# Direction of the shifted reads in the circular shift-and-gate stage of the macaron kernel

A Trainium2 kernel in Tile, reviewed for correctness before it was run.

## The reference

~~~python
import numpy as np
import jax
import jax.numpy as jnp
def _softmax(x, axis=-1):
    return jax.nn.softmax(x, axis=axis)
def _gelu(x):
    return jax.nn.gelu(x, approximate=True)
def _silu(x):
    return jax.nn.silu(x)
def _sigmoid(x):
    return jax.nn.sigmoid(x)
def _layernorm(x, axis=-1, eps=1e-05):
    m = jnp.mean(x, axis=axis, keepdims=True)
    v = jnp.var(x, axis=axis, keepdims=True)
    return (x - m) / jnp.sqrt(v + eps)
def _scatter_add(tgt, idx, src, axis=0):
    return tgt.at[idx].add(src)
def _segment_sum(src, seg, n):
    return jax.ops.segment_sum(src, seg, n)
kernel_name = 'mk_macaron_d2_jaxref_r8_f4e529'
def setup_inputs(seed: int=0):
    np.random.seed(seed)
    _w = jnp.asarray
    def _L0_attn_setup():
        import math
        import jax, jax.numpy as jnp
        import numpy as np
        D_MODEL = 128
        N_HEADS = 16
        D_K = D_MODEL // N_HEADS
        D_C = 32
        B, S = (2, 256)
        key = jax.random.key(seed)
        ks = jax.random.split(key, 7)
        sd = lambda fan_in: 1.0 / math.sqrt(fan_in)
        return {'x': jax.random.normal(ks[0], (B, S, D_MODEL), dtype=jnp.float32), 'W_dq': jax.random.uniform(ks[1], (D_MODEL, D_C), minval=-sd(D_MODEL), maxval=sd(D_MODEL), dtype=jnp.float32), 'W_uq': jax.random.uniform(ks[2], (D_C, N_HEADS * D_K), minval=-sd(D_C), maxval=sd(D_C), dtype=jnp.float32), 'W_dkv': jax.random.uniform(ks[3], (D_MODEL, D_C), minval=-sd(D_MODEL), maxval=sd(D_MODEL), dtype=jnp.float32), 'W_uk': jax.random.uniform(ks[4], (D_C, N_HEADS * D_K), minval=-sd(D_C), maxval=sd(D_C), dtype=jnp.float32), 'W_uv': jax.random.uniform(ks[5], (D_C, N_HEADS * D_K), minval=-sd(D_C), maxval=sd(D_C), dtype=jnp.float32), 'W_o': jax.random.uniform(ks[6], (N_HEADS * D_K, D_MODEL), minval=-sd(N_HEADS * D_K), maxval=sd(N_HEADS * D_K), dtype=jnp.float32)}
    _L0_attn_in = _L0_attn_setup()
    def _L0_ffn_setup():
        import jax, jax.numpy as jnp
        import numpy as np
        DIM = 128
        HID = 352
        E = 8
        TOP_K = 2
        EPS = 1e-06
        def _rmsnorm(x, w):
            var = jnp.mean(jnp.square(x), axis=-1, keepdims=True)
            return x * jax.lax.rsqrt(var + EPS) * w
        key = jax.random.key(seed)
        ks = jax.random.split(key, 5)
        x = jax.random.normal(ks[0], (4, 256, DIM), dtype=jnp.float32)
        norm_weight = jnp.ones((DIM,), dtype=jnp.float32)
        router_weight = jax.random.normal(ks[1], (E, DIM), dtype=jnp.float32) * 0.02
        gate_up_weight = jax.random.normal(ks[2], (E, 2 * HID, DIM), dtype=jnp.float32) * (0.02 / np.sqrt(E))
        down_weight = jax.random.normal(ks[3], (E, DIM, HID), dtype=jnp.float32) * (0.02 / np.sqrt(E))
        residual_alpha = jnp.float32(1.0)
        return {'x': x, 'norm_weight': norm_weight, 'router_weight': router_weight, 'gate_up_weight': gate_up_weight, 'down_weight': down_weight, 'residual_alpha': residual_alpha}
    _L0_ffn_in = _L0_ffn_setup()
    def _L1_attn_setup():
        import jax, jax.numpy as jnp
        import numpy as np
        SHIFTS = (-32, -16, -4, -1, 1, 4, 16, 32)
        LN_EPS = 1e-05
        key = jax.random.key(seed)
        k_x, k_g, k_v, k_gm, k_bt = jax.random.split(key, 5)
        B, L, D = (4, 512, 128)
        n = len(SHIFTS) + 1
        scale = 1.0 / np.sqrt(D)
        x = jax.random.normal(k_x, (B, L, D), dtype=jnp.float32)
        gate_W = jax.random.normal(k_g, (n * D, D), dtype=jnp.float32) * scale
        value_W = jax.random.normal(k_v, (D, D), dtype=jnp.float32) * scale
        gamma = jnp.ones((D,), dtype=jnp.float32)
        beta = jnp.zeros((D,), dtype=jnp.float32)
        return {'x': x, 'gate_W': gate_W, 'value_W': value_W, 'gamma': gamma, 'beta': beta}
    _L1_attn_in = _L1_attn_setup()
    def _L1_ffn_setup():
        import jax, jax.numpy as jnp
        import numpy as np
        DIM = 128
        def _reference_tuple_inner(x, W_r, W_k, W_v, mu_r, mu_k):
            B, T, C = x.shape
            x_prev = jnp.concatenate([jnp.zeros((B, 1, C), x.dtype), x[:, :-1, :]], axis=1)
            xr = mu_r * x + (1.0 - mu_r) * x_prev
            xk = mu_k * x + (1.0 - mu_k) * x_prev
            r = jax.nn.sigmoid(jnp.einsum('btc,dc->btd', xr, W_r))
            k = jnp.einsum('btc,dc->btd', xk, W_k)
            k_act = jnp.square(jax.nn.relu(k))
            out = r * jnp.einsum('btc,dc->btd', k_act, W_v)
            new_state = x[:, -1, :]
            return (out, new_state)
        key = jax.random.key(seed)
        ks = jax.random.split(key, 6)
        B, T, C = (8, 256, DIM)
        x = jax.random.normal(ks[0], (B, T, C), dtype=jnp.float32)
        s = 1.0 / np.sqrt(C)
        W_r = jax.random.uniform(ks[1], (C, C), jnp.float32, -s, s)
        W_k = jax.random.uniform(ks[2], (C, C), jnp.float32, -s, s)
        W_v = jax.random.uniform(ks[3], (C, C), jnp.float32, -s, s)
        mu_r = jax.random.uniform(ks[4], (C,), jnp.float32)
        mu_k = jax.random.uniform(ks[5], (C,), jnp.float32)
        return {'x': x, 'W_r': W_r, 'W_k': W_k, 'W_v': W_v, 'mu_r': mu_r, 'mu_k': mu_k}
    _L1_ffn_in = _L1_ffn_setup()
    _d = {'L0_attn_x': _L0_attn_in['x'], 'L0_attn_W_dq': _L0_attn_in['W_dq'], 'L0_attn_W_uq': _L0_attn_in['W_uq'], 'L0_attn_W_dkv': _L0_attn_in['W_dkv'], 'L0_attn_W_uk': _L0_attn_in['W_uk'], 'L0_attn_W_uv': _L0_attn_in['W_uv'], 'L0_attn_W_o': _L0_attn_in['W_o'], 'L0_ffn_norm_weight': _L0_ffn_in['norm_weight'], 'L0_ffn_router_weight': _L0_ffn_in['router_weight'], 'L0_ffn_gate_up_weight': _L0_ffn_in['gate_up_weight'], 'L0_ffn_down_weight': _L0_ffn_in['down_weight'], 'L0_ffn_residual_alpha': _L0_ffn_in['residual_alpha'], 'L1_attn_gate_W': _L1_attn_in['gate_W'], 'L1_attn_value_W': _L1_attn_in['value_W'], 'L1_attn_gamma': _L1_attn_in['gamma'], 'L1_attn_beta': _L1_attn_in['beta'], 'L1_ffn_W_r': _L1_ffn_in['W_r'], 'L1_ffn_W_k': _L1_ffn_in['W_k'], 'L1_ffn_W_v': _L1_ffn_in['W_v'], 'L1_ffn_mu_r': _L1_ffn_in['mu_r'], 'L1_ffn_mu_k': _L1_ffn_in['mu_k']}
    _x0 = _d['L0_attn_x']
    _d['L0_attn_x'] = jax.random.normal(jax.random.fold_in(jax.random.key(seed), 1), (8, 256, 128), dtype=_x0.dtype)
    del _x0
    return _d
def reference(L0_attn_x, L0_attn_W_dq, L0_attn_W_uq, L0_attn_W_dkv, L0_attn_W_uk, L0_attn_W_uv, L0_attn_W_o, L0_ffn_norm_weight, L0_ffn_router_weight, L0_ffn_gate_up_weight, L0_ffn_down_weight, L0_ffn_residual_alpha, L1_attn_gate_W, L1_attn_value_W, L1_attn_gamma, L1_attn_beta, L1_ffn_W_r, L1_ffn_W_k, L1_ffn_W_v, L1_ffn_mu_r, L1_ffn_mu_k):
    def _L0_attn_ref(x, W_dq, W_uq, W_dkv, W_uk, W_uv, W_o):
        import math
        import jax, jax.numpy as jnp
        import numpy as np
        D_MODEL = 128
        N_HEADS = 16
        D_K = D_MODEL // N_HEADS
        D_C = 32
        B, S = (2, 256)
        Bx, Sx, _ = x.shape
        c_q = x @ W_dq
        Q = (c_q @ W_uq).reshape(Bx, Sx, N_HEADS, D_K)
        c_kv = x @ W_dkv
        K = (c_kv @ W_uk).reshape(Bx, Sx, N_HEADS, D_K)
        V = (c_kv @ W_uv).reshape(Bx, Sx, N_HEADS, D_K)
        scores = jnp.einsum('bqhd,bkhd->bhqk', Q, K) / math.sqrt(D_K)
        causal = jnp.tril(jnp.ones((Sx, Sx), dtype=bool))
        scores = jnp.where(causal, scores, -jnp.inf)
        attn = jax.nn.softmax(scores, axis=-1)
        out = jnp.einsum('bhqk,bkhd->bqhd', attn, V).reshape(Bx, Sx, N_HEADS * D_K)
        return out @ W_o
    def _L0_ffn_ref(x, norm_weight, router_weight, gate_up_weight, down_weight, residual_alpha):
        import jax, jax.numpy as jnp
        import numpy as np
        DIM = 128
        HID = 352
        E = 8
        TOP_K = 2
        EPS = 1e-06
        def _rmsnorm(x, w):
            var = jnp.mean(jnp.square(x), axis=-1, keepdims=True)
            return x * jax.lax.rsqrt(var + EPS) * w
        normed = _rmsnorm(x, norm_weight)
        logits = jnp.einsum('bsd,ed->bse', normed, router_weight)
        probs = jax.nn.softmax(logits, axis=-1)
        topk_w, topk_idx = jax.lax.top_k(probs, TOP_K)
        topk_w = topk_w / jnp.sum(topk_w, axis=-1, keepdims=True)
        combine = jnp.sum(jax.nn.one_hot(topk_idx, E, dtype=normed.dtype) * topk_w[..., None], axis=-2)
        moe_out = jnp.zeros_like(x)
        for e in range(E):
            gu = jnp.einsum('bsd,hd->bsh', normed, gate_up_weight[e])
            gate, up = (gu[..., :HID], gu[..., HID:])
            hidden = jax.nn.silu(gate) * up
            out_e = jnp.einsum('bsh,dh->bsd', hidden, down_weight[e])
            moe_out = moe_out + combine[..., e, None] * out_e
        alpha = jnp.clip(residual_alpha, -0.5, 2.0)
        return x + alpha * moe_out
    def _L1_attn_ref(x, gate_W, value_W, gamma, beta):
        import jax, jax.numpy as jnp
        import numpy as np
        SHIFTS = (-32, -16, -4, -1, 1, 4, 16, 32)
        LN_EPS = 1e-05
        B, L, D = x.shape
        n = len(SHIFTS) + 1
        v = jnp.einsum('bld,ed->ble', x, value_W)
        stacked = jnp.stack([v] + [jnp.roll(v, -s, axis=1) for s in SHIFTS], axis=2)
        gates = jax.nn.sigmoid(jnp.einsum('bld,ed->ble', x, gate_W))
        gates = gates.reshape(B, L, n, D)
        out = jnp.sum(stacked * gates, axis=2)
        mu = jnp.mean(out, axis=-1, keepdims=True)
        var = jnp.mean(jnp.square(out - mu), axis=-1, keepdims=True)
        return (out - mu) * jax.lax.rsqrt(var + LN_EPS) * gamma + beta
    def _L1_ffn_ref(x, W_r, W_k, W_v, mu_r, mu_k):
        import jax, jax.numpy as jnp
        import numpy as np
        DIM = 128
        def _reference_tuple_inner(x, W_r, W_k, W_v, mu_r, mu_k):
            B, T, C = x.shape
            x_prev = jnp.concatenate([jnp.zeros((B, 1, C), x.dtype), x[:, :-1, :]], axis=1)
            xr = mu_r * x + (1.0 - mu_r) * x_prev
            xk = mu_k * x + (1.0 - mu_k) * x_prev
            r = jax.nn.sigmoid(jnp.einsum('btc,dc->btd', xr, W_r))
            k = jnp.einsum('btc,dc->btd', xk, W_k)
            k_act = jnp.square(jax.nn.relu(k))
            out = r * jnp.einsum('btc,dc->btd', k_act, W_v)
            new_state = x[:, -1, :]
            return (out, new_state)
        return _reference_tuple_inner(x, W_r, W_k, W_v, mu_r, mu_k)[0]
    x = L0_attn_x
    x = x + 0.5 * _L0_ffn_ref(_layernorm(x, axis=-1), L0_ffn_norm_weight, L0_ffn_router_weight, L0_ffn_gate_up_weight, L0_ffn_down_weight, L0_ffn_residual_alpha)
    x = x + _L0_attn_ref(_layernorm(x, axis=-1), L0_attn_W_dq, L0_attn_W_uq, L0_attn_W_dkv, L0_attn_W_uk, L0_attn_W_uv, L0_attn_W_o)
    x = x + 0.5 * _L0_ffn_ref(_layernorm(x, axis=-1), L0_ffn_norm_weight, L0_ffn_router_weight, L0_ffn_gate_up_weight, L0_ffn_down_weight, L0_ffn_residual_alpha)
    x = x + 0.5 * _L1_ffn_ref(_layernorm(x, axis=-1), L1_ffn_W_r, L1_ffn_W_k, L1_ffn_W_v, L1_ffn_mu_r, L1_ffn_mu_k)
    x = x + _L1_attn_ref(_layernorm(x, axis=-1), L1_attn_gate_W, L1_attn_value_W, L1_attn_gamma, L1_attn_beta)
    x = x + 0.5 * _L1_ffn_ref(_layernorm(x, axis=-1), L1_ffn_W_r, L1_ffn_W_k, L1_ffn_W_v, L1_ffn_mu_r, L1_ffn_mu_k)
    return x
~~~

## The kernel before

This version gave wrong values:

~~~text
output 0 (8, 256, 128): relative error 2.327e-01 (under 2e-2 is asked for); farthest at (1, 80, 93): 4.086520671844482 for 0.22093628346920013
~~~

~~~python
from contextlib import ExitStack
import concourse.bass as bass
import concourse.tile as tile
from concourse import mybir
from concourse.masks import make_identity
from concourse._compat import with_exitstack
F32 = mybir.dt.float32
BF16 = mybir.dt.bfloat16
AF = mybir.ActivationFunctionType
ALU = mybir.AluOpType
AX = mybir.AxisListType
PSUM = bass.MemoryType.PSUM
P = 128
NG = 4
GT = 4
S = 256
E = 8
HID = 352
CH = ((0, 128), (128, 128), (256, 96))
NH = 16
DK = 8
DC = 32
SHIFTS = (0, -32, -16, -4, -1, 1, 4, 16, 32)
PAD = 32
NEG = -1e30
LN_EPS = 1e-5
RMS_EPS = 1e-6
@with_exitstack
def tile_macaron(ctx: ExitStack, tc: tile.TileContext, a: dict, out: bass.AP):
    nc = tc.nc
    const = ctx.enter_context(tc.tile_pool(name="const", bufs=1))
    wk = ctx.enter_context(tc.tile_pool(name="wk", bufs=2))
    ps_tp = ctx.enter_context(tc.tile_pool(name="ps_tp", bufs=2, space=PSUM))
    def ctile(name, shape, dtype=F32):
        return const.tile(shape, dtype, tag=name, name=name)
    x = [ctile(f"x{g}", [P, GT, P]) for g in range(NG)]
    xv = a["x"].rearrange("(g t p) d -> g p t d", p=P, t=GT)
    nc.sync.dma_start(out=x[0], in_=xv[0])
    norm_w = ctile("norm_w", [P, 1])
    nc.scalar.dma_start(out=norm_w, in_=a["norm_w"])
    router = ctile("router", [P, E])
    nc.scalar.dma_start(out=router, in_=a["routerT"])
    ha = ctile("ha", [P, 1])
    nc.scalar.dma_start(out=ha, in_=a["alpha"].partition_broadcast(P))
    gu = [ctile(f"gu{e}", [P, 2 * HID]) for e in range(E)]
    dw = [ctile(f"dw{e}", [P, len(CH), P]) for e in range(E)]
    for e in range(E):
        nc.sync.dma_start(out=gu[e], in_=a["guT"][e])
        nc.scalar.dma_start(
            out=dw[e][:, 0:2, :], in_=a["dwT"][e, 0:256, :].rearrange("(c p) d -> p c d", p=P)
        )
        nc.scalar.dma_start(out=dw[e][0:96, 2, :], in_=a["dwT"][e, 256:352, :])
        if e < NG - 1:
            nc.sync.dma_start(out=x[e + 1], in_=xv[e + 1])
    wd = ctile("wd", [P, 2 * DC])
    nc.sync.dma_start(out=wd[:, 0:DC], in_=a["W_dq"])
    nc.sync.dma_start(out=wd[:, DC : 2 * DC], in_=a["W_dkv"])
    wu = ctile("wu", [2 * DC, P])
    nc.sync.dma_start(out=wu[0:DC, :], in_=a["W_uq"])
    nc.sync.dma_start(out=wu[DC : 2 * DC, :], in_=a["W_uk"])
    wuv = ctile("wuv", [2 * DC, P])
    nc.sync.dma_start(out=wuv[DC : 2 * DC, :], in_=a["W_uv"])
    wo = ctile("wo", [P, P])
    nc.sync.dma_start(out=wo, in_=a["W_o"])
    wr = ctile("wr", [P, P])
    nc.sync.dma_start(out=wr, in_=a["WrT"])
    wkk = ctile("wkk", [P, P])
    nc.sync.dma_start(out=wkk, in_=a["WkT"])
    wv = ctile("wv", [P, P])
    nc.sync.dma_start(out=wv, in_=a["WvT"])
    mu_r = ctile("mu_r", [P, 1])
    nc.sync.dma_start(out=mu_r, in_=a["mu_r"])
    mu_k = ctile("mu_k", [P, 1])
    nc.sync.dma_start(out=mu_k, in_=a["mu_k"])
    vw = ctile("vw", [P, P])
    nc.sync.dma_start(out=vw, in_=a["valueT"])
    gw = ctile("gw", [P, len(SHIFTS) * P])
    nc.sync.dma_start(out=gw, in_=a["gateT"])
    gamma = ctile("gamma", [P, P])
    nc.sync.dma_start(out=gamma, in_=a["gamma"].partition_broadcast(P))
    beta = ctile("beta", [P, P])
    nc.sync.dma_start(out=beta, in_=a["beta"].partition_broadcast(P))
    ident = ctile("ident", [P, P])
    make_identity(nc, ident)
    ident_b = ctile("ident_b", [P, P], BF16)
    nc.vector.tensor_copy(ident_b, ident)
    lower = ctile("lower", [P, E, E])
    nc.gpsimd.memset(lower, 1.0)
    nc.gpsimd.affine_select(
        out=lower, in_=lower, compare_op=ALU.is_gt, fill=0.0, base=0,
        pattern=[[1, E], [-1, E]], channel_multiplier=0,
    )
    mask_q = ctile("mask_q", [P, 4, P], BF16)
    nc.gpsimd.memset(mask_q, 0.0)
    nc.gpsimd.affine_select(
        out=mask_q, in_=mask_q, compare_op=ALU.is_ge, fill=NEG, base=0,
        pattern=[[0, 4], [-1, P]], channel_multiplier=1,
    )
    mask_k = ctile("mask_k", [P, 4, P], BF16)
    nc.gpsimd.memset(mask_k, 0.0)
    nc.gpsimd.affine_select(
        out=mask_k, in_=mask_k, compare_op=ALU.is_ge, fill=NEG, base=0,
        pattern=[[0, 4], [1, P]], channel_multiplier=-1,
    )
    onerow = ctile("onerow", [P, 1])
    nc.vector.tensor_reduce(
        out=onerow, in_=ident.rearrange("p (j r) -> p j r", r=32)[:, :, DK], axis=AX.X, op=ALU.add
    )
    nc.vector.tensor_scalar(ha, ha, -0.5, 2.0, ALU.max, ALU.min)
    nc.vector.tensor_scalar(ha, ha, 0.5, None, ALU.mult)
    wup = ctile("wup", [2 * DC, NH, 32])
    nc.gpsimd.memset(wup, 0.0)
    nc.vector.tensor_copy(wup[:, :, 0:DK], wu.rearrange("p (h d) -> p h d", d=DK))
    mpad = [[ctile(f"mpad{b}{q}", [P, 4, 4, 32]) for q in range(2)] for b in range(2)]
    for row in mpad:
        for m in row:
            nc.gpsimd.memset(m, 0.0)
    def stats(src, moe=False):
        st = wk.tile([P, GT, 6], F32, tag="st", name="st", bufs=3)
        mv = wk.tile([P, GT, 2], F32, tag="mv", name="mv", bufs=3)
        for t in range(GT):
            nc.vector.bn_stats(st[:, t, :], src[:, t, :])
        for t in range(GT):
            nc.vector.bn_aggr(mv[:, t, :], st[:, t, :])
        n = 2 if moe else 1
        vv = wk.tile([P, n, GT], F32, tag=f"vv{n}", name="vv", bufs=3)
        nc.vector.tensor_scalar(vv[:, 0, :], mv[:, :, 1], LN_EPS, None, ALU.add)
        if moe:
            nc.vector.tensor_scalar(
                vv[:, 1, :], mv[:, :, 1], 1.0 + RMS_EPS, LN_EPS * RMS_EPS, ALU.mult, ALU.add
            )
        sd = wk.tile([P, n, GT], F32, tag=f"sd{n}", name="sd", bufs=3)
        nc.scalar.activation(sd, vv, AF.Sqrt)
        rs = wk.tile([P, n, GT], F32, tag=f"rs{n}", name="rs", bufs=3)
        nc.vector.reciprocal(rs, sd)
        return mv, rs
    def normalise(dst, src, mv, rs, k=0):
        for t in range(GT):
            nc.vector.tensor_scalar(
                dst[:, t, :], src[:, t, :], mv[:, t, 0:1], rs[:, k, t : t + 1],
                ALU.subtract, ALU.mult,
            )
    def transposed(src, n=GT):
        pt = ps_tp.tile([P, GT, P], F32, tag="tp", name="pt")
        for t in range(n):
            nc.tensor.transpose(pt[:, t, :], src[:, t, :], ident)
        return pt
    def layer_norm_T(g):
        mv, rs = stats(x[g])
        y = wk.tile([P, GT, P], F32, tag="y", name="y")
        normalise(y, x[g], mv, rs)
        return transposed(y)
    def moe_prep(g):
        mv, rs = stats(x[g], moe=True)
        n = wk.tile([P, GT, P], F32, tag="n", name="n")
        normalise(n, x[g], mv, rs, 1)
        pt = transposed(n)
        nT = wk.tile([P, GT * P], F32, tag="nT", name="nT")
        nc.scalar.activation(nT, pt.rearrange("p t d -> p (t d)"), AF.Copy, scale=norm_w)
        y = wk.tile([P, GT, P], F32, tag="y", name="y")
        normalise(y, x[g], mv, rs, 0)
        nc.vector.scalar_tensor_tensor(x[g], y, 0.5, x[g], ALU.mult, ALU.add)
        pl = ps_tp.tile([P, GT, E], F32, tag="tp", name="pl")
        for t in range(GT):
            nc.tensor.matmul(
                pl[:, t, :], lhsT=nT[:, bass.ts(t, P)], rhs=router, start=True, stop=True
            )
        mx = wk.tile([P, GT, 1], F32, tag="mx", name="mx")
        nc.vector.tensor_reduce(out=mx, in_=pl, axis=AX.X, op=ALU.max)
        lg = wk.tile([P, GT, E], F32, tag="lg", name="lg")
        nc.vector.tensor_tensor(lg, pl, mx.to_broadcast([P, GT, E]), ALU.subtract)
        ex = wk.tile([P, GT, E], F32, tag="ex", name="ex")
        nc.scalar.activation(ex, lg, AF.Exp)
        shape = [P, GT, E, E]
        other = ex.unsqueeze(2).to_broadcast(shape)
        own = ex.unsqueeze(3).to_broadcast(shape)
        gt = wk.tile(shape, F32, tag="gt", name="gt")
        nc.vector.tensor_tensor(gt, other, own, ALU.is_gt)
        eq = wk.tile(shape, F32, tag="eq", name="eq")
        nc.vector.tensor_tensor(eq, other, own, ALU.is_equal)
        nc.vector.tensor_tensor(eq, eq, lower.unsqueeze(1).to_broadcast(shape), ALU.mult)
        nc.vector.tensor_tensor(gt, gt, eq, ALU.add)
        rank = wk.tile([P, GT, E], F32, tag="rank", name="rank")
        nc.vector.tensor_reduce(out=rank, in_=gt, axis=AX.X, op=ALU.add)
        top = wk.tile([P, GT, E], F32, tag="top", name="top")
        nc.vector.scalar_tensor_tensor(top, rank, 2.0, ex, ALU.is_lt, ALU.mult)
        sm = wk.tile([P, GT, 1], F32, tag="sm", name="sm")
        nc.vector.tensor_reduce(out=sm, in_=top, axis=AX.X, op=ALU.add)
        ri = wk.tile([P, GT, 1], F32, tag="ri", name="ri")
        nc.vector.reciprocal(ri, sm)
        nc.vector.tensor_scalar(ri, ri, ha, None, ALU.mult)
        comb = wk.tile([P, GT, E], F32, tag="comb", name="comb")
        nc.vector.tensor_tensor(comb, top, ri.to_broadcast([P, GT, E]), ALU.mult)
        return nT, comb
    def moe_body(g, prepared, ps):
        nT, comb = prepared
        def down(e, h):
            po = ps.tile([P, GT, P], F32, tag="dn", name="po", bufs=2)
            for t in range(GT):
                for c, (_, k) in enumerate(CH):
                    nc.tensor.matmul(
                        po[:, t, :], lhsT=h[:k, c, bass.ts(t, P)], rhs=dw[e][:k, c, :],
                        start=(c == 0), stop=(c == len(CH) - 1),
                    )
            for t in range(GT):
                nc.vector.scalar_tensor_tensor(
                    x[g][:, t, :], po[:, t, :], comb[:, t, e : e + 1], x[g][:, t, :],
                    ALU.mult, ALU.add,
                )
        before = None
        for e in range(E):
            h = wk.tile([P, len(CH), GT * P], F32, tag="h", name="h")
            for c, (c0, k) in enumerate(CH):
                pg = ps.tile([P, GT * P], F32, tag="mm", name="pg", bufs=4)
                nc.tensor.matmul(
                    pg[:k, :], lhsT=gu[e][:, c0 : c0 + k], rhs=nT, start=True, stop=True
                )
                pu = ps.tile([P, GT * P], F32, tag="mm", name="pu", bufs=4)
                nc.tensor.matmul(
                    pu[:k, :], lhsT=gu[e][:, HID + c0 : HID + c0 + k], rhs=nT,
                    start=True, stop=True,
                )
                sg = wk.tile([P, GT * P], F32, tag="sg", name="sg", bufs=3)
                nc.scalar.activation(sg[:k, :], pg[:k, :], AF.Silu)
                nc.vector.tensor_tensor(h[:k, c, :], sg[:k, :], pu[:k, :], ALU.mult)
            if before is not None:
                down(*before)
            before = (e, h)
        down(*before)
    def attn_prep(g):
        pt = layer_norm_T(g)
        yT = wk.tile([P, GT * P], F32, tag="nT", name="yT")
        nc.scalar.copy(yT, pt.rearrange("p t d -> p (t d)"))
        return yT
    def attn_body(g, yT, ps):
        def proj():
            return ps_tp.tile([P, GT * P], F32, tag="tp", name="pj")
        pc = proj()
        nc.tensor.matmul(pc[: 2 * DC, :], lhsT=wd, rhs=yT, start=True, stop=True)
        cT = wk.tile([2 * DC, GT * P], F32, tag="cT", name="cT")
        nc.scalar.copy(cT, pc[: 2 * DC, :])
        qT = wk.tile([P, 4, GT * P], F32, tag="qT", name="qT")
        kT = wk.tile([P, 4, GT * P], F32, tag="kT", name="kT")
        for hg in range(4):
            pq = proj()
            nc.tensor.matmul(
                pq, lhsT=wup[0:DC, 4 * hg : 4 * hg + 4, :].rearrange("p j r -> p (j r)"),
                rhs=cT[0:DC, :], start=True, stop=True,
            )
            nc.scalar.copy(qT[:, hg, :], pq)
            pk = proj()
            nc.tensor.matmul(
                pk, lhsT=wup[DC : 2 * DC, 4 * hg : 4 * hg + 4, :].rearrange("p j r -> p (j r)"),
                rhs=cT[DC : 2 * DC, :], start=True, stop=True,
            )
            nc.vector.tensor_scalar(kT[:, hg, :], pk, onerow, None, ALU.add)
        va = wk.tile([P, GT, NH, DK + 1], F32, tag="va", name="va")
        nc.gpsimd.memset(va[:, :, :, DK : DK + 1], 1.0)
        pv = proj()
        for t in range(GT):
            nc.tensor.matmul(
                pv[:, bass.ts(t, P)], lhsT=cT[DC : 2 * DC, bass.ts(t, P)],
                rhs=wuv[DC : 2 * DC, :], start=True, stop=True,
            )
        nc.vector.tensor_copy(
            va[:, :, :, 0:DK], pv.rearrange("p (t h d) -> p t h d", h=NH, d=DK)
        )
        def scores(jp, rows, rt, cols, ct, mask):
            sc = ps.tile([P, 2, 4, P], F32, tag="sc", name="sc", bufs=2)
            if mask is not None:
                for jj in range(2):
                    nc.tensor.matmul(sc[:, jj], lhsT=ident_b, rhs=mask, start=True, stop=False)
            for hg in range(4):
                for jj in range(2):
                    r = slice(32 * (2 * jp + jj), 32 * (2 * jp + jj) + 32)
                    nc.tensor.matmul(
                        sc[:, jj, hg, :],
                        lhsT=rows[r, hg, bass.ts(rt, P)], rhs=cols[r, hg, bass.ts(ct, P)],
                        start=(mask is None), stop=(mask is None or hg == 3),
                    )
            return sc
        def greatest(b):
            t0, t1 = 2 * b, 2 * b + 1
            m0, m1 = mpad[b]
            tmp = wk.tile([P, 2, 4, 4], F32, tag="mtmp", name="mtmp")
            for jp in range(2):
                js = slice(2 * jp, 2 * jp + 2)
                def take(dst, sc):
                    nc.vector.tensor_reduce(out=dst, in_=sc, axis=AX.X, op=ALU.max, negate=True)
                take(m0[:, :, js, DK].rearrange("p h j -> p j h"), scores(jp, qT, t0, kT, t0, mask_q))
                take(tmp[:, 0, js, :], scores(jp, qT, t1, kT, t0, None))
                take(tmp[:, 1, js, :], scores(jp, qT, t1, kT, t1, mask_q))
            nc.vector.tensor_tensor(
                m1[:, :, :, DK].rearrange("p h j -> p j h"), tmp[:, 0], tmp[:, 1], ALU.min
            )
            for h2 in range(2):
                pm = ps_tp.tile([P, 2, 2, P], F32, tag="tp", name="pm")
                for i in range(2):
                    for q in range(2):
                        nc.tensor.transpose(
                            pm[:, i, q, :],
                            mpad[b][q][:, 2 * h2 + i].rearrange("p j r -> p (j r)"), ident,
                        )
                dst = qT[:, 2 * h2 : 2 * h2 + 2, b * S : (b + 1) * S]
                nc.vector.tensor_tensor(
                    dst, dst, pm.rearrange("p i q n -> p i (q n)"), ALU.add
                )
        def attend(b):
            t0, t1 = 2 * b, 2 * b + 1
            po = ps.tile([P, 2, NH, DK + 1], F32, tag="po", name="po", bufs=2)
            def probs(jp, kt, qt, mask):
                sc = scores(jp, kT, kt, qT, qt, mask)
                ep = wk.tile([P, 2, 4, P], F32, tag="ep", name="ep", bufs=4)
                nc.scalar.activation(ep, sc, AF.Exp, scale=DK ** -0.5)
                return ep
            def values(jp, q, parts):
                for hg in range(4):
                    for jj in range(2):
                        h = 4 * hg + 2 * jp + jj
                        for n, (ep, t) in enumerate(parts):
                            nc.tensor.matmul(
                                po[:, q, h, :], lhsT=ep[:, jj, hg, :], rhs=va[:, t, h, :],
                                start=(n == 0), stop=(n == len(parts) - 1),
                            )
            waiting = None
            for jp in range(2):
                e0 = probs(jp, t0, t0, mask_k)
                if waiting is not None:
                    values(*waiting)
                e1 = probs(jp, t0, t1, None)
                e2 = probs(jp, t1, t1, mask_k)
                values(jp, 0, [(e0, t0)])
                waiting = (jp, 1, [(e1, t0), (e2, t1)])
            values(*waiting)
            return po
        def project(b, po):
            ri = wk.tile([P, 2, NH, 1], F32, tag="rden", name="rden")
            nc.vector.reciprocal(ri, po[:, :, :, DK : DK + 1])
            o = wk.tile([P, 2, P], F32, tag="o", name="o")
            nc.vector.tensor_tensor(
                o.rearrange("p q (h d) -> p q h d", d=DK), po[:, :, :, 0:DK],
                ri.to_broadcast([P, 2, NH, DK]), ALU.mult,
            )
            pt = transposed(o, 2)
            oT = wk.tile([P, 2, P], F32, tag="oT", name="oT")
            nc.scalar.copy(oT, pt[:, 0:2, :])
            pr = ps_tp.tile([P, 2, P], F32, tag="tp", name="pr")
            for q in range(2):
                nc.tensor.matmul(pr[:, q, :], lhsT=oT[:, q, :], rhs=wo, start=True, stop=True)
            dst = x[g][:, 2 * b : 2 * b + 2, :]
            nc.vector.tensor_tensor(dst, dst, pr, ALU.add)
        greatest(0)
        greatest(1)
        po0 = attend(0)
        po1 = attend(1)
        project(0, po0)
        project(1, po1)
    def mix_prep(g):
        pt = layer_norm_T(g)
        yT = wk.tile([P, 2, S + 1], F32, tag="w6", name="yTs")
        nc.gpsimd.memset(yT[:, :, 0:1], 0.0)
        nc.scalar.copy(yT[:, :, 1 : S + 1], pt.rearrange("p (b t) d -> p b (t d)", b=2))
        now, prev = yT[:, :, 1 : S + 1], yT[:, :, 0:S]
        df = wk.tile([P, 2, S], F32, tag="w5", name="df")
        nc.gpsimd.tensor_tensor(df, now, prev, ALU.subtract)
        xk = wk.tile([P, 2, S], F32, tag="xk", name="xk")
        nc.vector.scalar_tensor_tensor(xk, df, mu_k, prev, ALU.mult, ALU.add)
        xr = wk.tile([P, 2, S], F32, tag="xr", name="xr")
        nc.vector.scalar_tensor_tensor(xr, df, mu_r, prev, ALU.mult, ALU.add)
        return xk, xr
    def mix_body(g, prepared, ps):
        xk, xr = (t.rearrange("p b s -> p (b s)") for t in prepared)
        pk = ps.tile([P, GT * P], F32, tag="mm", name="pk", bufs=4)
        nc.tensor.matmul(pk, lhsT=wkk, rhs=xk, start=True, stop=True)
        pr = ps.tile([P, GT, P], F32, tag="mm", name="pr", bufs=4)
        for t in range(GT):
            nc.tensor.matmul(pr[:, t, :], lhsT=xr[:, bass.ts(t, P)], rhs=wr, start=True, stop=True)
        rk = wk.tile([P, GT * P], F32, tag="w1", name="rk")
        nc.scalar.activation(rk, pk, AF.Relu)
        ka = wk.tile([P, GT * P], F32, tag="w2", name="ka")
        nc.gpsimd.tensor_tensor(ka, rk, rk, ALU.mult)
        r = wk.tile([P, GT, P], F32, tag="w4", name="r")
        nc.scalar.activation(r, pr, AF.Sigmoid)
        pv = ps.tile([P, GT, P], F32, tag="dn", name="pv", bufs=2)
        for t in range(GT):
            nc.tensor.matmul(pv[:, t, :], lhsT=ka[:, bass.ts(t, P)], rhs=wv, start=True, stop=True)
        rv = wk.tile([P, GT, P], F32, tag="w3", name="rv")
        nc.vector.scalar_tensor_tensor(rv, pv, 0.5, r, ALU.mult, ALU.mult)
        nc.gpsimd.tensor_tensor(x[g], x[g], rv, ALU.add)
    def mix_out(g, prepared, ps):
        mix_body(g, prepared, ps)
        nc.sync.dma_start(out=out.rearrange("(g t p) d -> g p t d", p=P, t=GT)[g], in_=x[g])
    def shift_prep(g):
        pt = layer_norm_T(g)
        yT = wk.tile([P, GT * P], F32, tag="nT", name="yT")
        nc.scalar.copy(yT, pt.rearrange("p t d -> p (t d)"))
        return yT
    def shift_body(g, yT, ps):
        pv = ps.tile([P, 2, S], F32, tag="mm", name="pv", bufs=4)
        nc.tensor.matmul(
            pv.rearrange("p b s -> p (b s)"), lhsT=vw, rhs=yT, start=True, stop=True
        )
        vT = wk.tile([P, 2, S + 2 * PAD], F32, tag="w6", name="vT")
        nc.scalar.copy(vT[:, :, PAD : PAD + S], pv)
        nc.scalar.copy(vT[:, :, 0:PAD], pv[:, :, S - PAD : S])
        nc.scalar.copy(vT[:, :, PAD + S : 2 * PAD + S], pv[:, :, 0:PAD])
        acc = {}
        for n, s in enumerate(SHIFTS):
            pg = ps.tile([P, 2, S], F32, tag="mm", name="pgt", bufs=4)
            nc.tensor.matmul(
                pg.rearrange("p b s -> p (b s)"), lhsT=gw[:, bass.ts(n, P)], rhs=yT,
                start=True, stop=True,
            )
            gs = wk.tile([P, 2, S], F32, tag="w1", name="gs")
            nc.scalar.activation(gs, pg, AF.Sigmoid)
            on = "gpsimd" if n % 3 == 1 else "vector"
            eng = getattr(nc, on)
            shifted = vT[:, :, PAD - s : PAD - s + S]
            if on not in acc:
                acc[on] = wk.tile([P, 2, S], F32, tag="w4" if on == "vector" else "w5", name=f"acc_{on}")
                eng.tensor_tensor(acc[on], gs, shifted, ALU.mult)
            else:
                pd = wk.tile([P, 2, S], F32, tag="w2" if on == "vector" else "w3", name=f"pd_{on}")
                eng.tensor_tensor(pd, gs, shifted, ALU.mult)
                eng.tensor_tensor(acc[on], acc[on], pd, ALU.add)
        nc.vector.tensor_tensor(acc["vector"], acc["vector"], acc["gpsimd"], ALU.add)
        po = ps.tile([P, GT, P], F32, tag="dn", name="po", bufs=2)
        flat = acc["vector"].rearrange("p b s -> p (b s)")
        for t in range(GT):
            nc.tensor.transpose(po[:, t, :], flat[:, bass.ts(t, P)], ident)
        mv, rs = stats(po)
        z = wk.tile([P, GT, P], F32, tag="y", name="z")
        normalise(z, po, mv, rs)
        shape = [P, GT, P]
        nc.gpsimd.tensor_tensor(x[g], x[g], beta.unsqueeze(1).to_broadcast(shape), ALU.add)
        nc.vector.tensor_tensor(z, z, gamma.unsqueeze(1).to_broadcast(shape), ALU.mult)
        nc.vector.tensor_tensor(x[g], x[g], z, ALU.add)
    stages = [
        (moe_prep, moe_body),
        (attn_prep, attn_body),
        (moe_prep, moe_body),
        (mix_prep, mix_body),
        (shift_prep, shift_body),
        (mix_prep, mix_out),
    ]
    todo = [(s, g) for s in range(len(stages)) for g in range(NG)]
    ready = stages[0][0](0)
    pool = None
    for i, (s, g) in enumerate(todo):
        now = ready
        if i + 1 < len(todo):
            s1, g1 = todo[i + 1]
            ready = stages[s1][0](g1)
        if g == 0 and s in (0, 1, 2):
            if pool is not None:
                pool.close()
            pool = ExitStack()
            ps = pool.enter_context(tc.tile_pool(name=f"ps{s}", bufs=2, space=PSUM))
        stages[s][1](g, now, ps)
    pool.close()
def kernel(**inputs):
    import numpy as np
    import concourse.bacc as bacc
    from concourse.bass_utils import run_bass_kernel_spmd
    def given(name):
        return np.asarray(inputs[name])
    host = {
        "x": given("L0_attn_x").reshape(-1, P),
        "W_dq": given("L0_attn_W_dq"),
        "W_dkv": given("L0_attn_W_dkv"),
        "W_uq": given("L0_attn_W_uq"),
        "W_uk": given("L0_attn_W_uk"),
        "W_uv": given("L0_attn_W_uv"),
        "W_o": given("L0_attn_W_o"),
        "norm_w": given("L0_ffn_norm_weight").reshape(P, 1),
        "routerT": given("L0_ffn_router_weight").T,
        "guT": given("L0_ffn_gate_up_weight").transpose(0, 2, 1),
        "dwT": given("L0_ffn_down_weight").transpose(0, 2, 1),
        "alpha": given("L0_ffn_residual_alpha").reshape(1),
        "gateT": given("L1_attn_gate_W").T,
        "valueT": given("L1_attn_value_W").T,
        "gamma": given("L1_attn_gamma"),
        "beta": given("L1_attn_beta"),
        "WrT": given("L1_ffn_W_r").T,
        "WkT": given("L1_ffn_W_k").T,
        "WvT": given("L1_ffn_W_v").T,
        "mu_r": given("L1_ffn_mu_r").reshape(P, 1),
        "mu_k": given("L1_ffn_mu_k").reshape(P, 1),
    }
    nc = bacc.Bacc("TRN2", target_bir_lowering=False, num_devices=1)
    arrays, args = {}, {}
    for name, v in host.items():
        v = np.ascontiguousarray(v)
        arrays[f"in_{name}"] = v
        args[name] = nc.dram_tensor(
            f"in_{name}", v.shape, mybir.dt.from_np(v.dtype), kind="ExternalInput"
        ).ap()
    out = nc.dram_tensor("out_0", (NG * GT * P, P), F32, kind="ExternalOutput").ap()
    with tile.TileContext(nc) as tc:
        tile_macaron(tc, args, out)
    r = run_bass_kernel_spmd(nc, [arrays], core_ids=[0])
    return r.results[0]["out_0"].reshape(8, S, P)
~~~

## The change

The shift-and-gate mixer keeps the value projection feature-major in `vT`, with 32 wrapped columns on each side of every sequence, so that each circular shift becomes a plain slice. The edit makes the slice for shift `s` start at `PAD + s`, so that position `l` reads `v[l + s]`, as `jnp.roll(v, -s)` does. Each slice is multiplied by its own sigmoid gate and accumulated on VectorE or GpSimd. The sum is transposed back, normalised and added to `x`.

~~~diff
--- before.py
+++ after.py
@@ -414,9 +414,9 @@
             gs = wk.tile([P, 2, S], F32, tag="w1", name="gs")
             nc.scalar.activation(gs, pg, AF.Sigmoid)
             on = "gpsimd" if n % 3 == 1 else "vector"
             eng = getattr(nc, on)
-            shifted = vT[:, :, PAD - s : PAD - s + S]
+            shifted = vT[:, :, PAD + s : PAD + s + S]
             if on not in acc:
                 acc[on] = wk.tile([P, 2, S], F32, tag="w4" if on == "vector" else "w5", name=f"acc_{on}")
                 eng.tensor_tensor(acc[on], gs, shifted, ALU.mult)
             else:
~~~

## The check

The check is the build for the chip, then a run in the instruction-level simulator with its race detector on. The run must end, and the outputs must be finite and agree with the reference within bounds. The ways it can end:

A. it passes
B. a data race: two accesses to the same memory (SBUF, PSUM or DRAM) that nothing orders, a PSUM bank conflict among them
C. a semaphore race: a wait that different increments can meet, or an increment or clear that is not ordered with a wait and can change what the wait sees
D. deadlock or hang: instructions wait on each other for ever, whether the build finds the cycle, the simulator stops, or the run times out
E. NaN or inf turns up in an output or on the way
F. wrong values: finite, but they differ from the reference by more than the check allows
G. a read of memory that was never written or still holds another tile's data, or an access out of bounds
H. the build refuses the kernel: no space, an operand or instruction that the hardware rules do not allow, or a check of the builder such as low-precision accumulation
I. the chip stops the program with an error

## The review, before the run

**Direction and pairing.** `jnp.roll(v, -s, axis=1)[l]` is `v[(l + s) mod L]`. Column `PAD + l` of `vT` holds `v[l]`, so the slice must begin at `PAD + s`, as it now does. Gate order agrees: `SHIFTS` starts with 0 and then follows the reference, and `gw[:, bass.ts(n, P)]` holds rows `n*128..n*128+127` of `gate_W`, transposed.

**Bounds and wrap.** `s` runs from -32 to 32, so starts run from 0 to 64 and ends from 256 to 320. The tile has `S + 2 * PAD` = 320 columns. Columns 0..31 come from `pv[:, :, S - PAD : S]` and 288..319 from `pv[:, :, 0:PAD]`, which is the correct wrap. The copies treat the two sequences separately. All 320 columns are written, so nothing unwritten is read.

**Does the old error fit this cause alone?** Gates are sigmoids of roughly unit normals, with variance near 0.043. Reversing a ± pair gives error `(g_s - g_-s)(v_+ - v_-)`, so four pairs give 4·(2·0.043)·2 ≈ 0.69 var(v). The gated sum has 9·(0.25 + 0.043) ≈ 2.64 var(v). The ratio is about 0.51 of a unit LayerNorm output. The final `x` has rms near sqrt(4 + 1) ≈ 2.24, which predicts 0.23, against 0.2327 measured. A small second fault could hide beneath that, so the other stages need reading.

**Mix stage.** `df * mu + prev` equals `mu*now + (1-mu)*prev`, with column 0 cleared for each sequence. The operand orders for `wkk`, `wr` and `wv` match the einsums, and the 0.5 is applied once.

**Attention.**
- `onerow` is 1 at partitions 8, 40, 72 and 104. The transposed `mpad` puts the negated maximum in the same rows of `qT`, so the product subtracts the maximum.
- `mask_q` keeps p ≥ k and `mask_k` keeps q ≥ p, both causal.
- The mask matmul starts the bank and the heads then accumulate. Unmasked heads each start on their own columns and finish in one matmul.
- In `po`, each two-part group finishes before another starts, so the bank-wide clearing of written bits, described on the Trainium skill's "PSUM — Partial Sum Buffer" page, destroys no partial sum.

**MoE.** The second `vv` row gives sqrt(v(1+RMS_EPS) + LN_EPS·RMS_EPS), which is the exact composition of the two norms. `lower` breaks ties towards the lower index, `ha` is 0.5·clip(alpha), and `x += 0.5*y` happens once. Expert outputs are tiny, so a flipped near-tie would not show.

**Ordering of `vT`.** ScalarE makes three writes, followed by VectorE reads for n = 0, 2, 3, 5, 6, 8 and GpSimd reads for n = 1, 4, 7. Tile tracks the overlap of each slice with each copy. For n=1 the read moves from columns 64..319 to 0..255, so it needs the left-pad copy instead of the right-pad copy. Both copies are issued before the loop. Reuse of `w6` waits for all accessors.

**Slots and accumulators.** The two `acc` tiles have separate tags, `w4` and `w5`, and so do the products, `w2` and `w3`. `gs` shares two `w1` slots, each freed by its one multiply. No allocation changed.

**PSUM.** MoE and the later stages use 4 + 2 banks beside two for `ps_tp`. Attention uses 2·2 + 2 + 2 = 8. GpSimd reads only SBUF copies.

**Legality.** Slices remain unit-step fp32 from partition 0. The VectorE inputs share a start quadrant, so the hang rule of the Trainium skill's "VectorE: DVE Perf Modes" page does not apply.

**Stage order.** Preparation of group 0 for the next stage precedes the body of group 3, but it touches only `x[0]`, which is already complete.

**Numerics.** Matmul data is fp32 apart from the masks and their identity. The diagonal survives masking, so denominators are positive.

The place deserving least trust is the attention stage. Its output rms is only about 0.03, so an error there would barely have shown in the earlier figure; the index tracing above finds none.

Chances: A 0.93, B 0.01, C 0.005, D 0.01, E 0.005, F 0.03, G 0.005, H 0.0025, I 0.0025.

Forecast: A.

## The result

The version passed the check.

## Why

**What decides it.** The two versions differ in one line. With `shifted = vT[:, :, PAD - s : PAD - s + S]` the check reported a relative error of 2.327e-01. With `PAD + s` it passes under the same 2e-2 bound. Everything else is unchanged, so the slice direction was what broke the earlier version.

**Direction.** The reference uses `jnp.roll(v, -s, axis=1)`, which puts `v[(l + s) mod 256]` at position `l`. Column `PAD + l` of `vT` holds `v[l]`, so a slice that starts at `PAD + s` gives `v[l + s]`. `SHIFTS` is symmetric, so the old line read the same nine slices overall but paired each with the gate of the opposite shift. That is why the old output stayed finite and was only partly wrong. Reversing four pairs predicts an error of about 0.51 of a unit LayerNorm output, or about 0.23 of the final rms, close to the measured figure.

**Bounds and wrap.** Starts run from 0 to 64 and ends from 256 to 320, and the tile has `S + 2 * PAD` = 320 columns. The three `nc.scalar.copy` lines fill 32..287, 0..31 and 288..319 for each sequence separately. Without the copy into `vT[:, :, 0:PAD]`, the slice for -32 would read 32 columns per sequence that this tile never wrote. The `w6` slots held `yTs` in the mix stage before, so those bytes would still belong to an earlier tile, and the simulator refuses such a read (not run). With the two wrap sources exchanged, values would be finite but wrong near the sequence ends (not run).

**Ordering of `vT`.** ScalarE writes it. VectorE reads it for n = 0, 2, 3, 5, 6 and 8, and GpSimd for n = 1, 4 and 7. The reads follow the copies in code, and Tile derives the waits from overlapping accesses. The new direction changes which pad each trip with a non-zero shift depends on: n = 1 now needs the left pad, n = 8 the right. A hand-written wait tied to the former pad could have become wrong; none exists here.

**Accumulators and `x[g]`.** VectorE and GpSimd add into separate tiles, tags `w4` and `w5`, with products in `w2` and `w3`. They meet at `nc.vector.tensor_tensor(acc["vector"], acc["vector"], acc["gpsimd"], ALU.add)`, which reads the GpSimd tile after its last add. GpSimd then adds `beta` into `x[g]` before VectorE adds `z`; both touch the same tile, so Tile orders them.

**PSUM.** In this stage `mm` takes four banks, `dn` two and `ps_tp` two, which is all eight. Every gate matmul writes exactly one bank, 512 fp32, in a single `start=True, stop=True` matmul.

**What is not settled.** The passing error figure is not printed. A relative bound on the whole output also tests some stages weakly. By estimate, the attention output has an rms near 0.03 against a final rms near 2.24, and the expert outputs are smaller still. A modest fault there could stay under 2e-2, so for those stages the correctness argument rests on reading the indices more than on this run.

## On a chip

No run on a chip is shown, so timing and on-chip accuracy remain open. The Trainium skill's "ScalarE: Activation LUTs" page says activations are table approximations with an error budget per function, loose for `Sqrt`. How close `AF.Sqrt`, `AF.Exp`, `AF.Silu` and `AF.Sigmoid` stay to the reference on silicon is not shown here, since no run on a chip is shown.

## The review in hindsight

The forecast was right. The deciding step was not only checking the sign against `jnp.roll`, but asking whether the reversed direction alone explains the earlier number. The estimate "predicts 0.23, against 0.2327 measured" left little room for a second large fault, and the review said that a small one could still hide.

It also rechecked the part the edit moved: "For n=1 the read moves from columns 64..319 to 0..255", so a different copy must come first. That is where a sign change in a slice could turn into an ordering or unwritten-read problem.

One gap is real though harmless. The paragraphs on ordering and on slots cover `vT` and the accumulator tags but not the merge of `acc["gpsimd"]` into `acc["vector"]`, nor the GpSimd and VectorE additions to `x[g]` at the end of `shift_body`. Both are cross-engine accesses to one tile and deserved a line each. Tile orders them, as it does `vT`.

## What to carry to other kernels

When a shift sign is changed, write out which source element position 0 reads, then recheck both ends of every slice and which padding copy each trip now depends on. A symmetric list of shifts makes a reversed direction harder to see, because the same slices are read and only the pairing with the gates is wrong. Before trusting a one-line fix, estimate the error the suspected fault should cause and compare it with the measured one. Where a stage contributes little to the output, a pass under a relative bound says little about it.
